# A change to a kernel

A Trainium2 kernel in raw Bass. Each change is traced through the code before it is run; then its result is given, and at the end why.

## The inputs

The reference program's inputs, by name, type and shape:

~~~text
L0_attn_x: float32 [4, 1024, 128]
L0_attn_log_A_diag: float32 [128, 16]
L0_attn_B_w: float32 [16, 128]
L0_attn_C_w: float32 [128, 16]
L0_attn_D_vec: float32 [128]
L0_ffn_ln1_w: float32 [128]
L0_ffn_ln1_b: float32 [128]
L0_ffn_ln2_w: float32 [128]
L0_ffn_ln2_b: float32 [128]
L0_ffn_conv_w: float32 [128, 1, 3]
L0_ffn_attn_w: float32 [128, 384]
L0_ffn_proj_w: float32 [128, 128]
L0_ffn_router_w: float32 [128, 4]
L0_ffn_expert_wv: float32 [4, 128, 1024]
L0_ffn_expert_proj: float32 [4, 512, 128]
~~~

## The kernel

This version passes the check below. Parts that the changes do not touch are left out, as marked.

~~~python
from contextlib import ExitStack
import numpy as np
import concourse.bass as bass
from concourse import mybir
F32 = mybir.dt.float32
BF16 = mybir.dt.bfloat16
U32 = mybir.dt.uint32
ALU = mybir.AluOpType
ACT = mybir.ActivationFunctionType
AX_X = mybir.AxisListType.X
P = 128
NB = 4
T = 1024
D = 128
S = 16
CH = 8
G = D * S // P
# ... lines 18 to 20 left out
KT = T // P
NE = 4
DFF = 512
FT = DFF // P
EPS = 1e-5
# ... lines 26 to 31 stand in the diff
SCALE = float(1.0 / np.sqrt(np.float32(HD)))
VC = 9
VW = 32
C_IDENT, C_MASKQ, C_MASKK = 0, P, 2 * P
C_COS, C_SIN = 3 * P, 3 * P + T
C_DS = C_SIN + T
C_DD = C_DS + S
C_PU = C_DD + 8
C_PI = C_PU + 1
C_CM = C_PI + CH
C_ONE = C_CM + CH
C_LOW = C_ONE + P
C_K = C_LOW + P
# ... lines 45 to 51 stand in the diff
    c[:, C_IDENT:C_IDENT + P] = np.eye(P)
    c[:, C_MASKQ:C_MASKQ + P] = np.where(n[None, :] > n[:, None], MASKED, 0.0)
    c[:, C_MASKK:C_MASKK + P] = np.where(n[:, None] > n[None, :], MASKED, 0.0)
    inv = (1.0 / 10000.0 ** (np.arange(0, HD, 2, dtype=np.float32) / HD)).astype(np.float32)
    freq = np.arange(T, dtype=np.float32)[None, :] * inv[:, None]
    d = n % HD
    c[:, C_COS:C_COS + T] = np.cos(freq)[d % (HD // 2)]
    c[:, C_SIN:C_SIN + T] = np.sin(freq)[d % (HD // 2)] * np.where(d < HD // 2, -1, 1)[:, None]
    c[:, C_DS:C_DS + S] = (n % S)[:, None] == np.arange(S)[None, :]
    c[:, C_DD:C_DD + 8] = (n // S)[:, None] == np.arange(8)[None, :]
    j = n // S
    r = np.arange(CH)
    c[:, C_PU] = -(CH - 1 - j)
    c[:, C_PI:C_PI + CH] = -np.maximum(r[None, :] - j[:, None], 0)
    c[:, C_CM:C_CM + CH] = r[None, :] >= j[:, None]
    c[:, C_ONE:C_ONE + P] = 1.0
    c[:, C_LOW:C_LOW + P] = n[:, None] < n[None, :]
    c[:, C_K:C_K + NB * KT] = P * np.arange(NB * KT)
# ... lines 70 to 75 stand in the diff
        self.eng, self.sem, self.base, self.n = eng, sem, 0, 0
    def done(self, ins):
        ins.then_inc(self.sem, 1)
        self.n += 1
    def sync(self):
        self.eng.wait_ge(self.sem, self.base + self.n)
    def link(self, ins):
        self.done(ins)
        self.sync()
# ... lines 85 to 103 left out
def place(n, heads, i):
    at = heads.index(i)
    per = 4 if n == 128 else 2 if n == 256 else 1
    return at // per, (at % per) * n
def layer_kernel(nc, const, x, log_a, b_w, c_w, d_vec, ln1_w, ln1_b, ln2_w, ln2_b, conv_w,
                 attn_w, proj_w, router_w, expert_wv, expert_proj, out):
    ctx = ExitStack()
    with ctx:
        def sb(name, shape, dt=F32):
            return ctx.enter_context(nc.sbuf_tensor(name, shape, dt))
        def sem(name):
            return ctx.enter_context(nc.semaphore(name))
        cst = sb("cst", [P, C_COS])
        small = sb("small", [P, C_ALL - C_DS])
        def con(at, n):
            return small[:, at - C_DS:at - C_DS + n]
# ... lines 120 to 122 left out
        mask_k = sb("mask_k", [P, P], BF16)
        w_qkv = sb("w_qkv", [P, 3 * D])
        w_rot = sb("w_rot", [P, 2 * D])
        w_proj = sb("w_proj", [P, D])
        w_router = sb("w_router", [P, NE])
        vecs = sb("vecs", [P, 8])
        x1 = sb("x1", [P, NB, CH, D])
        v_all = sb("v_all", [P, NB, KT, NH, VC])
        o_all = sb("o_all", [P, NB, KT, D])
# ... lines 132 to 138 stand in the diff
                self.at = region
            def __call__(self, name, shape, dt=F32):
                size = int(np.prod(shape[1:])) * (2 if dt == BF16 else 4)
                t = nc.alloc_sbuf_tensor_at(name, shape, dt, offset=self.at)
                self.at += -(-size // 64) * 64
                assert self.at <= nc.sbuf_usable_end, (name, self.at)
                return t
        ra = Region()
        cos = ra("cos", [P, T])
# ... lines 148 to 194 left out
        m_part = [rb(f"m_part{j}", [32, P], BF16) for j in range(3)]
        rden = [rb(f"rden{n}", [P, 4, 4]) for n in range(2)]
        w_exp = rb("w_exp", [P, NE, WE])
        rc = Region()
# ... lines 199 to 205 stand in the diff
        hvc = [rc(f"hvc{u}", [P, 4, CH]) for u in range(2)]
        scc = [rc(f"scc{u}", [P, 4, CH]) for u in range(2)]
        lmax = [rc(f"lmax{u}", [P, CH]) for u in range(2)]
        pick = [rc(f"pick{u}", [P, CH, NE]) for u in range(2)]
        left = [rc(f"left{u}", [P, CH]) for u in range(2)]
        rowc = [rc(f"rowc{u}", [P, NE]) for u in range(2)]
        incl = [rc(f"incl{u}", [P, CH, NE]) for u in range(2)]
        offs = [rc(f"offs{u}", [P, NE]) for u in range(2)]
        rank = [rc(f"rank{u}", [P, CH]) for u in range(2)]
        count = rc("count", [P, NE])
        zero8 = rc("zero8", [P, CH])
# ... lines 217 to 222 stand in the diff
        jump_e = rc("jump_e", [P, NE])
        past = rc("past", [P, TILES, NE])
        past_j = rc("past_j", [P, TILES, NE])
# ... lines 226 to 245 stand in the diff
        s_weights = sem("weights_loaded")
        s_experts = sem("experts_loaded")
        s_set_act = sem("setup_act")
        s_set_dve = sem("setup_dve")
# ... lines 250 to 295 left out
        s_on = sem("half_normalised")
# ... lines 297 to 301 left out
        s_acc = [sem(f"acc_started{u}") for u in range(2)]
        s_varc = [sem(f"variance2_ready{u}") for u in range(2)]
        s_sdc = [sem(f"deviation2_ready{u}") for u in range(2)]
        s_zz = [sem(f"zz_ready{u}") for u in range(2)]
# ... lines 306 to 310 left out
        s_rp = [sem(f"ranks_ready{u}") for u in range(2)]
        s_dest = [sem(f"rows_chosen{u}") for u in range(2)]
        s_scat = [sem(f"tokens_scattered{u}") for u in range(2)]
        s_zfree = [sem(f"zz_free{u}") for u in range(2)]
# ... lines 315 to 332 stand in the diff
        block = ctx.enter_context(nc.Block())
# ... lines 334 to 340 stand in the diff
        HALF0 = sum(1 for e in EXPU if e[0] == 0)
        def tile_turn(k, slot):
            if isinstance(k, int):
                return 16 * (k // 4 + 1)
            return 4 * (k - slot) + 16
        @block.sync
        def _(sp):
            for dst, src in (
                (cst[:, :], const[:, 0:C_COS]), (small[:, :], const[:, C_DS:C_ALL]),
# ... lines 350 to 353 left out
            ):
                sp.dma_start(dst, src).then_inc(s_params, 16)
            for u in range(2):
                sp.dma_start(xt[u][:, :, :], x_v[u]).then_inc(s_x[u], 16)
            for dst, src in (
                (w_qkv[:, :], attn_w), (cos[:, :], const[:, C_COS:C_COS + T]),
                (sin[:, :], const[:, C_SIN:C_SIN + T]),
                (w_proj[:, :], proj_w), (w_router[:, :], router_w),
                (vecs[:, 0:1], ln1_w.rearrange("(d o) -> d o", o=1)),
                (vecs[:, 1:2], ln1_b.rearrange("(d o) -> d o", o=1)),
                (vecs[:, 2:3], ln2_w.rearrange("(d o) -> d o", o=1)),
                (vecs[:, 3:4], ln2_b.rearrange("(d o) -> d o", o=1)),
                (vecs[:, 4:7], conv_w.rearrange("c o k -> c (o k)")),
            ):
                sp.dma_start(dst, src).then_inc(s_weights, 16)
# ... lines 369 to 379 stand in the diff
                        for j, s, credit in ((0, s_cast1, 0), (1, s_cast2, 0), (2, s_cast3, CAST3_CREDIT)):
                            sp.wait_ge(s[k], 2 * i + u + 1 + credit)
                            dst = dram[2 * i + u].rearrange("h j d t -> j h d t")[j]
                            sp.dma_start(dst, part[k][j][:, :]
                                         ).then_inc(s_stored[k], 16)
            for k in range(2):
                sp.wait_ge(s_stored[k], 16 * 3 * NB + STORED_CREDIT)
            sp.wait_ge(s_clear, 2)
            def stage(b, g):
                q_g = q_parts[b].rearrange("h j d t -> (j d) h t")[:, 4 * g:4 * g + 4, :]
                k_g = k_parts[b].rearrange("h j d t -> (j d) h t")[:, 4 * g:4 * g + 4, :]
                for i in range(3):
                    sp.dma_start(qs[g][24 * i:24 * i + 24, :, :], q_g).then_inc(s_stage[g], 16)
                    for j in range(3):
                        at = 24 * i + 8 * j
                        sp.dma_start(ks[g][at:at + 8, :, :], k_g[8 * i:8 * i + 8]).then_inc(s_stage[g], 16)
                sp.dma_start(qs[g][96:99, :, :], zero3[:, :].unsqueeze(1).broadcast_to([3, 4, T])
                             ).then_inc(s_stage[g], 16)
            def max_rows(n, g):
                sp.wait_ge(s_mp, n + 1)
                for j in range(3):
                    sp.dma_start(qs[g][96 + j:97 + j, :, :], m_part[j][:, :]).then_inc(s_mrow, 16)
            for g in range(HG):
                stage(0, g)
                if g == 1:
                    for e in range(NE):
                        sp.dma_start(w_exp[:, e, 0:2 * DFF], expert_wv[e]).then_inc(s_experts, 16)
# ... lines 407 to 409 left out
            for g in range(HG):
                if g >= 1:
                    max_rows(g - 1, g - 1)
                if g >= 2:
                    sp.wait_ge(s_es, NEU * (g - 1))
                    stage(1, g - 2)
            with sp.Fori(1, NB - 1) as b:
                for g in range(HG):
                    max_rows(4 * b + g - 1, (g + 3) % 4)
                    sp.wait_ge(s_es, NEU * (4 * b + g - 1))
                    stage(b + 1 if g >= 2 else b, (g + 2) % 4)
            for g in range(HG):
                n = 4 * (NB - 1) + g
                max_rows(n - 1, (g + 3) % 4)
                if g < 2:
# ... lines 425 to 431 stand in the diff
            sp.wait_ge(s_tail, 16 * NE)
# ... lines 433 to 456 stand in the diff
        def _(pe):
            mm = nc.tensor.matmul
            def tp(out_, in_, k=P):
                return nc.tensor.transpose(out_, in_, ident[0:k, 0:k])
            pe.sem_inc(s_mr, MR_CREDIT)
            pe.sem_inc(s_ex, EX_CREDIT)
            for u in range(2):
                pe.sem_inc(s_vc[u], VC_CREDIT)
                pe.sem_inc(s_rope[u], ROPE_CREDIT)
            pe.sem_inc(s_oc, OC_CREDIT)
            for u in range(2):
                pe.sem_inc(s_rp[u], PK_CREDIT)
            pe.wait_ge(s_params, 16 * 8)
            tp(ps[:, 0, 0:S], bw_s[:, :], S).then_inc(s_set_pe, 1)
# ... lines 471 to 474 left out
            tp(ps[:, 2, G:2 * G], cw_g[:, :], G).then_inc(s_set_pe, 1)
# ... lines 476 to 558 left out
            def exp_unit(n, g, idx):
# ... lines 560 to 565 left out
                for h in heads:
                    bank, col = place(nq, heads, h)
                    first = col == 0
# ... lines 569 to 589 left out
            def turn_max(n, par):
                pe.wait_ge(s_mg, n + 1)
                tp(ps[0:32, MISC, 0:P], mx[par][:, :, :].rearrange("p h t -> p (h t)")).then_inc(s_mt, 1)
# ... lines 593 to 597 left out
            def step(mn, mb, mg, en, eg, first_exp=False, last_exp=False):
# ... lines 599 to 605 left out
                for k in range(NEU):
# ... lines 607 to 610 left out
                    if k == 2 and not first_exp:
                        pe.wait_ge(s_on, 2 * en - 1)
                        turn_out(en - 1, 1)
                    if k == 5:
                        if not first_exp:
                            pe.wait_ge(s_on, 2 * en)
# ... lines 617 to 643 left out
            pe.wait_ge(s_on, 2 * 4 * NB - 1)
            turn_out(4 * NB - 1, 1)
            pe.wait_ge(s_on, 2 * 4 * NB)
            pe.wait_ge(s_experts, 16 * 2 * NE)
            with pe.Fori(0, 2) as i:
                for u in range(2):
                    pe.wait_ge(s_oin[u], i + 1)
                    for t in range(KT):
                        last = tp(ps[:, 4 * u + t // 4, (t % 4) * P:(t % 4 + 1) * P], o_in[u][:, t, :])
                    last.then_inc(s_otr[u], 1)
                for u in range(2):
                    pe.wait_ge(s_oca[u], i + 1)
                    for r in range(CH):
                        last = mm(ps[:, 4 * u + 2 + r // 4, (r % 4) * P:(r % 4 + 1) * P],
                                  ocT[u][:, :, r], w_proj[:, :], start=(r % 4 == 0), stop=True,
                                  skip_group_check=True)
                    last.then_inc(s_pj[u], 1)
# ... lines 661 to 667 stand in the diff
                    for r in range(CH):
                        last = mm(ps[:, 4 * u + 2, r * NE:(r + 1) * NE], h2T[u][:, r, :], w_router[:, :],
                                  start=(r == 0), stop=True, skip_group_check=True)
                    last.then_inc(s_lg[u], 1)
                for u in range(2):
                    pe.wait_ge(s_rc[u], i + 1)
                    mm(ps[:, 4 * u + 3, 0:NE], con(C_LOW, P), rowc[u][:, :], start=True, stop=True,
                       skip_group_check=True)
                    mm(ps[:, 4 * u + 3, NE:2 * NE], con(C_ONE, P), rowc[u][:, :], start=False, stop=True,
# ... lines 677 to 719 stand in the diff
        def _(act):
            A = nc.scalar.activation
            for k in range(2):
                act.sem_inc(s_stored[k], STORED_CREDIT)
            act.sem_inc(s_pv, PV_CREDIT)
            act.sem_inc(s_ot, OT_CREDIT)
            act.wait_ge(s_params, 16 * 8)
            A(lg_d[:, :], lg_d[:, :], ACT.Exp)
            A(lg_g[:, :], lg_g[:, :], ACT.Exp).then_inc(s_set_act, 1)
            act.wait_ge(s_set_dve, 2)
            A(pu[:, :], aT[:, :], ACT.Exp, scale=small[:, C_PU - C_DS:C_PU - C_DS + 1])
            for r in range(CH):
                at = C_PI - C_DS + r
# ... lines 733 to 737 left out
            with act.Fori(0, 2) as i:
                for u in range(2):
                    act.wait_ge(s_xtr[u], i + 1)
                    A(xT[u][:, 0:4, :], ps[:, 4 * u, :].rearrange("p (r c) -> p r c", c=P),
                      ACT.Copy).then_inc(s_xTa[u], 1)
                for m in range(2):
                    for u in range(2):
                        act.wait_ge(s_var[u], 2 * i + m + 1)
                        src = mv[u][:, :, 1] if m == 0 else sc[u][:, 3, :]
                        A(sc[u][:, 4 * m, :], src, ACT.Sqrt, bias=eps_t[:, 0:1]).then_inc(s_sd[u], 1)
# ... lines 748 to 755 left out
                for k in range(2):
                    for u in range(2):
# ... lines 758 to 760 left out
                        A(part[k][0][:, :], tq[k][:, :], ACT.Copy).then_inc(s_cast1[k], 1)
                        act.wait_ge(s_rest1[k], m + 1)
                        A(part[k][1][:, :], tr[k][:, :], ACT.Copy).then_inc(s_cast2[k], 1)
# ... lines 764 to 769 left out
            def negate_max(n, first=False):
# ... lines 771 to 773 left out
                A(m_neg[:, :], ps[0:32, 5, 0:P], ACT.Copy, scale=-1.0).then_inc(s_mn, 1)
            def copy_out(n, half):
# ... lines 776 to 778 left out
                A(oT[half][:, :], ps[:, 4, :], ACT.Copy).then_inc(s_oc, 1)
            def exps(n, max_n):
                for k, (half, j, q0, nq, heads) in enumerate(EXPU):
# ... lines 782 to 785 left out
                    if nq == 384:
                        src = ps[:, pair:pair + 2, 0:nq]
                        dst = pT[k % 4][:, 0:w].rearrange("p (h q) -> p h q", h=2)
                    else:
                        src = banks(pair, 2)[:, 0:w]
                        dst = pT[k % 4][:, 0:w]
                    A(dst, src, ACT.Exp, scale=SCALE).then_inc(s_ex, 1)
# ... lines 793 to 805 left out
            with act.Fori(0, 2) as i:
                for u in range(2):
                    act.wait_ge(s_otr[u], i + 1 + OTR_CREDIT)
                    A(ocT[u][:, :, :].rearrange("c p r -> c (p r)"), banks(4 * u, 2), ACT.Copy
                      ).then_inc(s_oca[u], 1)
                for u in range(2):
                    act.wait_ge(s_varc[u], i + 1)
                    A(scc[u][:, 0, :], mvc[u][:, :, 1], ACT.Sqrt, bias=eps_t[:, 0:1]).then_inc(s_sdc[u], 1)
                for u in range(2):
                    act.wait_ge(s_zt[u], i + 1)
                    A(h2T[u][:, :, :].rearrange("c r p -> c (r p)"), banks(4 * u, 2), ACT.Identity,
                      scale=vecs[:, 2:3], bias=vecs[:, 3:4]).then_inc(s_h2[u], 1)
            def turned(k, s2, first=False):
# ... lines 819 to 846 stand in the diff
                    A(scc[u][:, 0, :], mvc[u][:, :, 1], ACT.Sqrt, bias=eps_t[:, 0:1]).then_inc(s_sdc[u], 1)
        @block.vector
        def _(dve):
            V = nc.vector
            chain = Chain(dve, s_dve)
            for k in range(2):
                dve.sem_inc(s_cast3[k], CAST3_CREDIT)
            def merge_halves(to, stats, tmp):
# ... lines 855 to 857 left out
                chain.link(V.tensor_tensor(tmp[:, 2, :], v0, v1, ALU.add))
                V.tensor_scalar(to[:, :, 0], tmp[:, 0, :], 0.5, None, ALU.mult)
                chain.link(V.scalar_tensor_tensor(out=tmp[:, 3, :], in0=tmp[:, 1, :], scalar=0.25,
                                                  in1=tmp[:, 1, :], op0=ALU.mult, op1=ALU.mult))
                return V.scalar_tensor_tensor(out=to[:, :, 1], in0=tmp[:, 2, :], scalar=1.0 / D,
                                              in1=tmp[:, 3, :], op0=ALU.mult, op1=ALU.add)
            V.memset(eps_t[:, :], EPS)
            V.memset(b_pad[:, :], 0.0)
# ... lines 866 to 872 stand in the diff
            V.tensor_copy(mask_k[:, :], cst[:, C_MASKK:C_MASKK + P])
            V.tensor_scalar(diag_d[:, :], ident, dv[:, 0:1], None, ALU.mult)
            V.tensor_copy(c_rep[:, :, :], cw_d[:, :].unsqueeze(1).broadcast_to([P, CH, S]))
            dve.wait_ge(s_set_act, 1)
            V.tensor_scalar(a_rep[:, :, :], lg_d[:, :].unsqueeze(1).broadcast_to([P, CH, S]),
                            RATE_MAX, None, ALU.min)
            chain.link(V.tensor_scalar(lg_g[:, :], lg_g[:, :], RATE_MAX, None, ALU.min))
            V.tensor_tensor(diag_d[:, :], diag_d[:, :], ident, ALU.add).then_inc(s_set_dve, 1)
# ... lines 881 to 896 left out
            for r in range(CH):
                at = C_CM - C_DS + r
# ... lines 899 to 905 left out
            with dve.Fori(0, 2) as i:
# ... lines 907 to 938 left out
                for u in range(2):
                    dve.wait_ge(s_hT[u], i + 1)
                    for k in range(3):
                        if k == 0:
                            ins = V.tensor_scalar(hc[u][:, :], hT[u][:, 0:T], vecs[:, 4:5], None, ALU.mult)
                        else:
                            ins = V.scalar_tensor_tensor(out=hc[u][:, :], in0=hT[u][:, k:T + k],
# ... lines 946 to 960 left out
            for k in range(2):
                dve.wait_ge(s_stored[k], 16 * 3 * NB + STORED_CREDIT)
# ... lines 963 to 982 left out
            def normalise(n, b, eg, half):
# ... lines 984 to 988 left out
                V.tensor_tensor(dst, o[:, :, :, 0:HD], rden[half][:, :, :].unsqueeze(3).broadcast_to([P, 4, 4, HD]),
                                ALU.mult).then_inc(s_on, 1)
# ... lines 991 to 1010 left out
            with dve.Fori(1, NB) as b:
# ... lines 1012 to 1015 left out
                assert chain.n == B_CHAIN, chain.n
            chain.base, chain.n = base + B_CHAIN * (NB - 1), 0
            step(None, None, 4 * NB - 2, NB - 1, 2, NB - 1)
            step(None, None, 4 * NB - 1, NB - 1, 3, NB - 1)
# ... lines 1020 to 1038 stand in the diff
            with dve.Fori(0, 2) as i:
                chain.base, chain.n = base + C_CHAIN * i, 0
                for u in range(2):
                    dve.wait_ge(s_pj[u], i + 1)
                    V.tensor_tensor(x2[u][:, :, :], x1[:, 2 * i + u, :, :],
                                    banks(4 * u + 2, 2).rearrange("p (r d) -> p r d", d=D), ALU.add
# ... lines 1045 to 1053 stand in the diff
                    pk = pick[u]
                    chain.link(V.tensor_reduce(lmax[u][:, :], lg, AX_X, ALU.max))
                    chain.link(V.tensor_tensor(pk[:, :, :], lg, lmax[u][:, :].unsqueeze(2).broadcast_to([P, CH, NE]),
                                               ALU.is_ge))
                    chain.link(V.tensor_scalar(left[u][:, :], pk[:, :, 0], -1.0, 1.0, ALU.mult, ALU.add))
                    for e in range(1, NE):
                        chain.link(V.tensor_tensor(pk[:, :, e], pk[:, :, e], left[u][:, :], ALU.mult))
                        if e < NE - 1:
                            chain.link(V.tensor_tensor(left[u][:, :], left[u][:, :], pk[:, :, e], ALU.subtract))
# ... lines 1063 to 1067 left out
                for u in range(2):
                    dve.wait_ge(s_rp[u], i + 1 + PK_CREDIT)
# ... lines 1070 to 1087 left out
            for e in range(1, NE):
                chain.link(V.tensor_tensor(cum_e[:, e:e + 1], cum_e[:, e:e + 1], cum_e[:, e - 1:e], ALU.add))
            V.tensor_scalar(jump_e[:, :], tiles_e[:, :], -float(P), float(REGION), ALU.mult, ALU.add)
            chain.link(V.tensor_tensor(past[:, :, :], con(C_TI, TILES).unsqueeze(2).broadcast_to([P, TILES, NE]),
                                       cum_e[:, :].unsqueeze(1).broadcast_to([P, TILES, NE]), ALU.is_ge))
            chain.link(V.tensor_tensor(past_j[:, :, :], past[:, :, :],
                                       jump_e[:, :].unsqueeze(1).broadcast_to([P, TILES, NE]), ALU.mult))
            V.tensor_reduce(tile_f[:, 0, :], past[:, :, :], AX_X, ALU.add)
            chain.link(V.tensor_reduce(tile_f[:, 1, :], past_j[:, :, :], AX_X, ALU.add))
# ... lines 1097 to 1125 stand in the diff
            F_CHAIN = 8
            base = chain.base + chain.n
# ... lines 1128 to 1141 stand in the diff
            G_ = nc.gpsimd
            for u in range(2):
# ... lines 1144 to 1149 stand in the diff
            for k in range(2):
                w = w_qkv[:, k * D:(k + 1) * D].rearrange("c (h a d) -> c h a d", a=2, d=HD // 2)
                r = w_rot[:, k * D:(k + 1) * D].rearrange("c (h a d) -> c h a d", a=2, d=HD // 2)
                G_.tensor_copy(r[:, :, 0, :], w[:, :, 1, :])
                G_.tensor_copy(r[:, :, 1, :], w[:, :, 0, :])
            pool.wait_ge(s_set_act, 2)
            G_.tensor_copy(decay[:, :, :], ph[:, CH - 1, :].unsqueeze(2).broadcast_to([P, G, P])
                           ).then_inc(s_pool, 1)
            pool.wait_ge(s_pool, 3)
            G_.memset(decay[:, :, 0:1], 0.0).then_inc(s_set_pool, 1)
            with pool.Fori(0, 2) as i:
# ... lines 1161 to 1165 left out
                for k in range(2):
                    for u in range(2):
                        m = 2 * i + u
                        pool.wait_ge(s_rope[u], 2 * i + k + 1 + ROPE_CREDIT)
                        G_.tensor_tensor(tq[k][:, :], tq[k][:, :], tr[k][:, :], ALU.add).then_inc(s_sum[k], 1)
# ... lines 1171 to 1178 left out
            for k in range(2):
                pool.wait_ge(s_stored[k], 16 * 3 * NB + STORED_CREDIT)
# ... lines 1181 to 1185 left out
            G_.memset(vs[1][:, :, :, :].rearrange("p t h c -> p (t h c)"), 0.0).then_inc(s_clear, 1)
# ... lines 1187 to 1191 left out
            def max_parts(n, first=False):
# ... lines 1193 to 1195 left out
                G_.tensor_tensor(m_part[0][:, :], m_neg[:, :], ones[:, :], ALU.mult).then_inc(s_mpc, 1)
                pool.wait_ge(s_mpc, 3 * n + 1)
                G_.tensor_tensor(m_res[:, :], m_neg[:, :], m_part[0][:, :], ALU.subtract).then_inc(s_mpc, 1)
                pool.wait_ge(s_mpc, 3 * n + 2)
                G_.tensor_tensor(m_part[1][:, :], m_res[:, :], ones[:, :], ALU.mult).then_inc(s_mpc, 1)
                pool.wait_ge(s_mpc, 3 * n + 3)
                G_.tensor_tensor(m_part[2][:, :], m_res[:, :], m_part[1][:, :], ALU.subtract).then_inc(s_mp, 1)
# ... lines 1203 to 1215 left out
            with pool.Fori(0, 2) as i:
                for u in range(2):
                    pool.wait_ge(s_otr[u], i + OTR_CREDIT)
                    pool.wait_ge(s_on, 2 * 4 * NB)
                    G_.tensor_copy(o_in[u][:, :, :], o_all[:, 2 * i + u, :, :]).then_inc(s_oin[u], 1)
                for u in range(2):
                    pool.wait_ge(s_x2[u], i + 1)
                    pool.wait_ge(s_on, 2 * 4 * NB)
                    G_.tensor_tensor(x1[:, 2 * i + u, :, :], x1[:, 2 * i + u, :, :], x2[u][:, :, :], ALU.add
                                     ).then_inc(s_acc[u], 1)
                for u in range(2):
                    pool.wait_ge(s_on, 2 * 4 * NB)
                    pool.wait_ge(s_dest[u], i + 1)
                    for r in range(CH):
                        G_.indirect_dma_start(
                            out=h_sorted, out_offset=bass.IndirectOffsetOnAxis(ap=dest_now[u][:, r:r + 1], axis=0),
                            in_=zz[u][:, r, :], in_offset=None).then_inc(s_scat[u], 16)
                for u in range(2):
                    pool.wait_ge(s_scat[u], 16 * CH * (i + 1))
                    pool.sem_inc(s_zfree[u], 1)
# ... lines 1236 to 1265 stand in the diff
_OUTS = [((NB, T, D), "float32")]
def kernel(**inputs):
    import numpy as _np
    import concourse.bacc as _bacc
    from concourse import mybir as _mybir
# ... lines 1271 to 1283 left out
~~~

## The check

Each version is built for the chip and then run in the instruction-level simulator with its race detector on. The run must end, and the outputs must be finite and agree with the reference within bounds. A version can fail by a data race, a semaphore race, a deadlock, NaN or inf, wrong values, a read of memory that it has not written, or a refusal by the build. The simulator fills memory that was never written with NaN and refuses most reads of bytes that still belong to an earlier tile.

## Change 1, to the kernel above

~~~diff
--- before.py
+++ after.py
@@ -26,6 +26,7 @@
 TILES = NB * KT + NE
 REGION = NB * T + P
 ROWS = NE * REGION + NE * P
+DI = D + 1
 WE = 2 * DFF + FT * D
 MASKED = -1e30
 RATE_MAX = 1e4
@@ -45,7 +46,9 @@
 C_TI = C_K + NB * KT
 C_ER = C_TI + TILES
 C_P = C_ER + NE
-C_ALL = C_P + 1
+C_ID = C_P + 1
+C_IDZ = C_ID + NB * CH
+C_ALL = C_IDZ + 2 * NE
 def constants():
     c = np.zeros((P, C_ALL), np.float32)
     n = np.arange(P)
@@ -70,6 +73,9 @@
     c[:, C_TI:C_TI + TILES] = np.arange(TILES)
     c[:, C_ER:C_ER + NE] = REGION * np.arange(NE) - 1
     c[:, C_P] = n
+    c[:, C_ID:C_ID + NB * CH] = (np.arange(NB)[None, :, None] * T + CH * n[:, None, None]
+                                 + np.arange(CH)[None, None, :]).reshape(P, NB * CH)
+    c[:, C_IDZ:C_IDZ + 2 * NE] = NB * T + n[:, None] + P * np.arange(2 * NE)[None, :]
     return c
 class Chain:
     def __init__(self, eng, sem):
@@ -132,7 +138,6 @@
         eps_t = sb("eps_t", [P, 1])
         ones = sb("ones", [32, P])
         zero3 = sb("zero3", [3, T], BF16)
-        zrow = sb("zrow", [P, D])
         region = nc.sbuf_base + 64 - nc.sbuf_base % 64
         class Region:
             def __init__(self):
@@ -199,7 +204,7 @@
         o_in = [rc(f"o_in{u}", [P, KT, D]) for u in range(2)]
         ocT = [rc(f"ocT{u}", [P, P, CH]) for u in range(2)]
         x2 = [rc(f"x2{u}", [P, CH, D]) for u in range(2)]
-        zz = [rc(f"zz{u}", [P, CH, D]) for u in range(2)]
+        zz = [rc(f"zz{u}", [P, CH, DI]) for u in range(2)]
         h2T = [rc(f"h2T{u}", [P, CH, P]) for u in range(2)]
         stc = [rc(f"stc{u}", [P, CH, 6]) for u in range(2)]
         mvc = [rc(f"mvc{u}", [P, CH, 2]) for u in range(2)]
@@ -217,6 +222,7 @@
         dest = rc("dest", [P, NB, CH], U32)
         dest_now = [rc(f"dest_now{u}", [P, CH], U32) for u in range(2)]
         tail = rc("tail", [P, NE], U32)
+        zrow = rc("zrow", [P, 2 * NE, DI])
         above = rc("above", [P, NE, NB * KT])
         tiles_e = rc("tiles_e", [P, NE])
         cum_e = rc("cum_e", [P, NE])
@@ -226,20 +232,22 @@
         tile_f = rc("tile_f", [P, 2, TILES])
         tile_expert = rc("tile_expert", [P, TILES], U32)
         tile_row = rc("tile_row", [P, TILES], U32)
-        h_row = [rc(f"h_row{k}", [P, D]) for k in range(4)]
+        h_row = [rc(f"h_row{k}", [P, DI]) for k in range(4)]
         hT_t = [rc(f"hT_t{k}", [P, P]) for k in range(2)]
-        w_st = [rc(f"w_st{k}", [P, WE]) for k in range(2)]
-        gate = [rc(f"gate{k}", [P, FT, P]) for k in range(2)]
-        act_v = [rc(f"act_v{k}", [P, FT, P]) for k in range(2)]
+        gate = [rc(f"gate{k}", [P, DFF]) for k in range(2)]
+        act_v = [rc(f"act_v{k}", [P, DFF]) for k in range(2)]
+        act_T = [rc(f"act_T{k}", [P, FT, P]) for k in range(2)]
         y_row = [rc(f"y_row{k}", [P, D]) for k in range(4)]
+        y_id = [rc(f"y_id{k}", [P, 1], U32) for k in range(4)]
+        yg = rc("yg", [P, NB, CH, D])
         assert rc.at <= rb.at - 4 * NE * WE
         ps = ctx.enter_context(nc.psum_tensor("ps", [P, 8, 512], F32))
         def banks(a, n):
             return ps[:, a:a + n, :].rearrange("p a c -> p (a c)")
         q_parts = nc.dram_tensor("q_parts", (NB, NH, 3, HD, T), BF16, kind="Internal").ap()
         k_parts = nc.dram_tensor("k_parts", (NB, NH, 3, HD, T), BF16, kind="Internal").ap()
-        h_sorted = nc.dram_tensor("h_sorted", (ROWS, D), F32, kind="Internal").ap()
-        y_sorted = nc.dram_tensor("y_sorted", (ROWS, D), F32, kind="Internal").ap()
+        h_sorted = nc.dram_tensor("h_sorted", (ROWS, DI), F32, kind="Internal").ap()
+        y_rows = nc.dram_tensor("y_rows", (NB * T + 2 * NE * P, D), F32, kind="Internal").ap()
         x_v = x.rearrange("b (p r) d -> b p r d", r=CH)
         out_v = out.rearrange("b (p r) d -> b p r d", r=CH)
         s_params = sem("params_loaded")
@@ -315,18 +323,21 @@
         s_plan = sem("tiles_planned")
         s_tail = sem("tails_cleared")
         s_zrow = sem("zeros_ready")
+        s_ysc = sem("expert_out_released")
+        s_id = sem("token_numbers_kept")
+        s_aT = sem("activations_transposed")
+        s_aTc = sem("activations_turned")
         s_zero = sem("spare_rows_cleared")
         s_hrow = [sem(f"tokens_loaded{k}") for k in range(4)]
         s_tT = sem("tokens_transposed")
         s_hTt = sem("tokens_turned")
-        s_wst = sem("expert_weights_copied")
         s_gv = sem("gate_value_ready")
         s_sg = sem("gate_silu_ready")
         s_av = sem("activations_ready")
         s_yy = sem("expert_out_ready")
         s_yr = sem("expert_out_copied")
         s_yst = [sem(f"expert_out_stored{k}") for k in range(4)]
-        s_yg = [sem(f"expert_out_gathered{u}") for u in range(2)]
+        s_yg = [sem(f"expert_out_loaded{u}") for u in range(2)]
         s_fin = [sem(f"sum_ready{u}") for u in range(2)]
         s_res = [sem(f"result_ready{u}") for u in range(2)]
         s_out = [sem(f"result_stored{u}") for u in range(2)]
@@ -334,7 +345,7 @@
         VC_CREDIT = ROPE_CREDIT = CAST3_CREDIT = 1
         STORED_CREDIT = 16
         MR_CREDIT, EX_CREDIT, PV_CREDIT, OC_CREDIT, OT_CREDIT = 2, 2, 4, 1, 2
-        OTR_CREDIT, OUT_CREDIT, ZFREE_CREDIT, PK_CREDIT = 1, 16, 1, 1
+        OTR_CREDIT, OUT_CREDIT, ZFREE_CREDIT, PK_CREDIT, RES_CREDIT = 1, 16, 1, 1, 1
         NMU, NEU = len(MAXU), len(EXPU)
         STAGE = 16 * 13
         MROW = 16 * 3
@@ -369,11 +380,6 @@
             for u in range(2):
                 sp.wait_ge(s_xtr[u], 1)
                 sp.dma_start(xt[u][:, :, :], x_v[2 + u]).then_inc(s_x[u], 16)
-            sp.wait_ge(s_zrow, 1)
-            sp.dma_start(h_sorted[NE * REGION:ROWS, :].rearrange("(k p) d -> p k d", p=P),
-                         zrow[:, :].unsqueeze(1).broadcast_to([P, NE, D])).then_inc(s_zero, 16)
-            sp.dma_start(y_sorted.rearrange("(k p) d -> p k d", p=P),
-                         zrow[:, :].unsqueeze(1).broadcast_to([P, ROWS // P, D])).then_inc(s_zero, 16)
             with sp.Fori(0, 2) as i:
                 for k, dram in ((0, q_parts), (1, k_parts)):
                     for u in range(2):
@@ -425,7 +431,10 @@
                     sp.wait_ge(s_es, NEU * (n - 1))
                     stage(NB - 1, g + 2)
             max_rows(4 * NB - 1, 3)
-            sp.wait_ge(s_zero, 16 * 2)
+            sp.wait_ge(s_zrow, 1)
+            sp.dma_start(h_sorted[NE * REGION:ROWS, :].rearrange("(e p) d -> p e d", p=P),
+                         zrow[:, NE:2 * NE, :]).then_inc(s_zero, 16)
+            sp.wait_ge(s_zero, 16)
             sp.wait_ge(s_plan, 1)
             for u in range(2):
                 sp.wait_ge(s_scat[u], 16 * 2 * CH)
@@ -433,24 +442,27 @@
             def load_tile(k, slot, wait=True):
                 if wait:
                     sp.wait_ge(s_tT, k - 3)
+                    sp.wait_ge(s_id, k - 3)
                 row = sp.value_load(tile_row[0:1, bass.ds(k, 1)], min_val=0, max_val=ROWS - P)
                 sp.dma_start(h_row[slot][:, :], h_sorted[bass.ds(row, P), :]).then_inc(s_hrow[slot], 16)
-            def store_tile(k, slot):
-                sp.wait_ge(s_yr, k + 1)
-                row = sp.value_load(tile_row[0:1, bass.ds(k, 1)], min_val=0, max_val=ROWS - P)
-                sp.dma_start(y_sorted[bass.ds(row, P), :], y_row[slot][:, :]).then_inc(s_yst[slot], 16)
             for k in range(4):
                 load_tile(k, k, wait=False)
-            with sp.Fori(0, TILES // 4 - 1) as m:
+            with sp.Fori(1, TILES // 4) as m:
                 for j in range(4):
-                    load_tile(4 * m + 4 + j, j)
-                    store_tile(4 * m + j, j)
-            for j in range(4):
-                store_tile(TILES - 4 + j, j)
+                    load_tile(4 * m + j, j)
+            for k in range(4):
+                sp.wait_ge(s_yst[k], tile_turn(TILES - 4 + k, k))
+            for i in range(2):
+                for u in range(2):
+                    b = 2 * i + u
+                    if i > 0:
+                        sp.wait_ge(s_yg[u], 16 * i)
+                    sp.dma_start(yg[:, b, :, :], y_rows[b * T:(b + 1) * T, :].rearrange("(p r) d -> p r d", r=CH)
+                                 ).then_inc(s_yg[u], 16)
             with sp.Fori(0, 2) as i:
                 for u in range(2):
-                    sp.wait_ge(s_res[u], i + 1)
-                    sp.dma_start(out_v[2 * i + u], zz[u][:, :, :]).then_inc(s_out[u], 16)
+                    sp.wait_ge(s_res[u], i + 1 + RES_CREDIT)
+                    sp.dma_start(out_v[2 * i + u], zz[u][:, :, 0:D]).then_inc(s_out[u], 16)
             for u in range(2):
                 sp.wait_ge(s_out[u], 32 + OUT_CREDIT)
         @block.tensor
@@ -661,7 +673,7 @@
                 for u in range(2):
                     pe.wait_ge(s_zz[u], i + 1)
                     for r in range(CH):
-                        last = tp(ps[:, 4 * u + r // 4, (r % 4) * P:(r % 4 + 1) * P], zz[u][:, r, :])
+                        last = tp(ps[:, 4 * u + r // 4, (r % 4) * P:(r % 4 + 1) * P], zz[u][:, r, 0:D])
                     last.then_inc(s_zt[u], 1)
                 for u in range(2):
                     pe.wait_ge(s_h2[u], i + 1)
@@ -677,43 +689,58 @@
                        skip_group_check=True).then_inc(s_rp[u], 1)
             for u in range(2):
                 pe.wait_ge(s_dest[u], 2)
-            def turn_tile(k, s4, s2):
+            HBANK, YBANK = 6, 7
+            def expert(k):
+                return pe.value_load(tile_expert[0:1, bass.ds(k, 1)], min_val=0, max_val=NE - 1)
+            def turn_tile(k, s4):
                 pe.wait_ge(s_hrow[s4], tile_turn(k, s4))
-                tp(ps[:, 4 + s2, 0:P], h_row[s4][:, :]).then_inc(s_tT, 1)
+                if not isinstance(k, int) or k > 0:
+                    pe.wait_ge(s_hTt, k)
+                tp(ps[:, HBANK, 0:P], h_row[s4][:, 0:D]).then_inc(s_tT, 1)
             def up(k, s2, first=False):
+                e = expert(k)
                 pe.wait_ge(s_hTt, k + 1)
-                pe.wait_ge(s_wst, k + 1)
                 if not first:
                     pe.wait_ge(s_av, k - 1)
                 for v in range(2):
-                    for f in range(FT):
-                        last = mm(ps[:, 2 * s2 + v, f * P:(f + 1) * P], w_st[s2][:, v * DFF + f * P:v * DFF + (f + 1) * P],
-                                  hT_t[s2][:, :], start=(f == 0), stop=True, skip_group_check=True)
-                    last.then_inc(s_gv, 1)
-            def down(k, s2, first=False):
+                    mm(ps[:, 2 * s2 + v, :], hT_t[s2][:, :], w_exp[:, e, v * DFF:(v + 1) * DFF],
+                       start=True, stop=True).then_inc(s_gv, 1)
+            def turn_activations(k, s2, first=False):
                 pe.wait_ge(s_av, k + 1)
                 if not first:
-                    pe.wait_ge(s_yr, k - 1)
+                    pe.wait_ge(s_aTc, k - 1)
                 for f in range(FT):
-                    last = mm(ps[:, 6 + s2, 0:D], act_v[s2][:, f, :], w_st[s2][:, 2 * DFF + f * D:2 * DFF + (f + 1) * D],
+                    last = tp(ps[:, 4 + s2, f * P:(f + 1) * P], act_v[s2][:, f * P:(f + 1) * P])
+                last.then_inc(s_aT, 1)
+            def down(k, s2, first=False):
+                e = expert(k)
+                pe.wait_ge(s_aTc, k + 1)
+                if not first:
+                    pe.wait_ge(s_yr, k)
+                for f in range(FT):
+                    at = 2 * DFF + f * D
+                    last = mm(ps[:, YBANK, 0:D], act_T[s2][:, f, :], w_exp[:, e, at:at + D],
                               start=(f == 0), stop=(f == FT - 1))
                 last.then_inc(s_yy, 1)
-            turn_tile(0, 0, 0)
-            up(0, 0, first=True)
-            turn_tile(1, 1, 1)
-            def work(k, j, start=2):
+            def work(k, j, start=4):
                 up(k, j % 2, first=(start < 2))
-                turn_tile(k + 1, (j + 1) % 4, (j + 1) % 2)
-                down(k - 1, (j + 1) % 2, first=(start < 3))
-            work(1, 1, 1)
-            work(2, 2, 2)
-            work(3, 3, 3)
+                if start > 0:
+                    turn_activations(k - 1, (j + 1) % 2, first=(start < 3))
+                turn_tile(k + 1, (j + 1) % 4)
+                if start > 1:
+                    down(k - 2, j % 2, first=(start < 3))
+            turn_tile(0, 0)
+            for k in range(4):
+                work(k, k, k)
             with pe.Fori(1, TILES // 4 - 1) as m:
                 for j in range(4):
-                    work(4 * m + j, j, 4)
+                    work(4 * m + j, j)
             for j in range(3):
-                work(TILES - 4 + j, j, 4)
+                work(TILES - 4 + j, j)
             up(TILES - 1, 1)
+            turn_activations(TILES - 2, 0)
+            down(TILES - 3, 1)
+            turn_activations(TILES - 1, 1)
             down(TILES - 2, 0)
             down(TILES - 1, 1)
         @block.scalar
@@ -819,28 +846,35 @@
                 act.wait_ge(s_tT, k + 1)
                 if not first:
                     act.wait_ge(s_gv, 2 * (k - 1))
-                A(hT_t[s2][:, :], ps[:, 4 + s2, 0:P], ACT.Identity, scale=vecs[:, 2:3], bias=vecs[:, 3:4]
+                A(hT_t[s2][:, :], ps[:, 6, 0:P], ACT.Identity, scale=vecs[:, 2:3], bias=vecs[:, 3:4]
                   ).then_inc(s_hTt, 1)
             def silu(k, s2, first=False):
                 act.wait_ge(s_gv, 2 * k + 1)
                 if not first:
                     act.wait_ge(s_av, k - 1)
-                A(gate[s2][:, :, :], ps[:, 2 * s2, :].rearrange("p (f t) -> p f t", t=P), ACT.Silu
-                  ).then_inc(s_sg, 1)
+                A(gate[s2][:, :], ps[:, 2 * s2, :], ACT.Silu).then_inc(s_sg, 1)
+            def activations_turned(k, s2, first=False):
+                act.wait_ge(s_aT, k + 1)
+                if not first:
+                    act.wait_ge(s_yy, k - 1)
+                A(act_T[s2][:, :, :].rearrange("p f t -> p (f t)"), ps[:, 4 + s2, :], ACT.Copy
+                  ).then_inc(s_aTc, 1)
+            def work(k, j, start=4):
+                silu(k, j % 2, first=(start < 2))
+                if start > 0:
+                    activations_turned(k - 1, (j + 1) % 2, first=(start < 3))
+                turned(k + 1, (j + 1) % 2, first=(start < 1))
             turned(0, 0, first=True)
-            silu(0, 0, first=True)
-            turned(1, 1, first=True)
-            for k in range(1, 4):
-                silu(k, k % 2, first=(k < 2))
-                turned(k + 1, (k + 1) % 2)
+            for k in range(4):
+                work(k, k, k)
             with act.Fori(1, TILES // 4 - 1) as m:
                 for j in range(4):
-                    silu(4 * m + j, j % 2)
-                    turned(4 * m + j + 1, (j + 1) % 2)
-            for k in range(TILES - 4, TILES):
-                silu(k, k % 2)
-                if k < TILES - 1:
-                    turned(k + 1, (k + 1) % 2)
+                    work(4 * m + j, j)
+            for j in range(3):
+                work(TILES - 4 + j, j)
+            silu(TILES - 1, 1)
+            activations_turned(TILES - 2, 0)
+            activations_turned(TILES - 1, 1)
             with act.Fori(0, 2) as i:
                 for u in range(2):
                     act.wait_ge(s_varc[u], 2 + i + 1)
@@ -866,7 +900,6 @@
             for u in range(2):
                 V.memset(hT[u][:, 0:2], 0.0)
             V.memset(zero3[:, :], 0.0)
-            V.memset(zrow[:, :], 0.0).then_inc(s_zrow, 1)
             dve.wait_ge(s_params, 16 * 8)
             V.tensor_copy(ident_b[:, :], ident)
             V.tensor_copy(mask_q[:, :], cst[:, C_MASKQ:C_MASKQ + P])
@@ -1020,19 +1053,20 @@
             normalise(4 * NB - 1, NB - 1, 3, 1)
             def moments(u, src):
                 for r in range(CH):
-                    last = V.bn_stats(stc[u][:, r, :], src[:, r, :])
+                    last = V.bn_stats(stc[u][:, r, :], src(r))
                 chain.link(last)
                 merge_halves(mvc[u], stc[u], hvc[u]).then_inc(s_varc[u], 1)
-            def normal(u, src, count_, free, signal):
-                dve.wait_ge(s_sdc[u], count_)
-                dve.wait_ge(s_varc[u], count_)
+            def normal(u, src, turn, signal):
+                dve.wait_ge(s_sdc[u], turn)
+                dve.wait_ge(s_varc[u], turn)
                 chain.link(V.reciprocal(scc[u][:, 1, :], scc[u][:, 0, :]))
-                free()
                 for r in range(CH):
-                    last = V.tensor_scalar(zz[u][:, r, :], src[:, r, :], mvc[u][:, r, 0:1],
+                    last = V.tensor_scalar(zz[u][:, r, 0:D], src(r), mvc[u][:, r, 0:1],
                                            scc[u][:, 1, r:r + 1], ALU.subtract, ALU.mult)
                 last.then_inc(signal, 1)
             V.memset(zero8[:, :], 0.0)
+            chain.link(V.memset(zrow[:, :, :], 0.0))
+            V.tensor_copy(zrow[:, :, D:DI].bitcast(U32), con(C_IDZ, 2 * NE).unsqueeze(2)).then_inc(s_zrow, 1)
             chain.link(V.memset(count[:, :], 0.0))
             C_CHAIN = 36
             base = chain.base + chain.n
@@ -1045,9 +1079,12 @@
                                     ).then_inc(s_x2[u], 1)
                 for u in range(2):
                     dve.wait_ge(s_x2[u], i + 1)
-                    moments(u, x2[u])
-                for u in range(2):
-                    normal(u, x2[u], i + 1, lambda: dve.wait_ge(s_zfree[u], i + ZFREE_CREDIT), s_zz[u])
+                    moments(u, lambda r: x2[u][:, r, :])
+                for u in range(2):
+                    dve.wait_ge(s_zfree[u], i + ZFREE_CREDIT)
+                    V.tensor_copy(zz[u][:, :, D:DI].bitcast(U32), con(C_ID, NB * CH).rearrange(
+                        "p (b r o) -> p b r o", r=CH, o=1)[:, 2 * i + u, :, :])
+                    normal(u, lambda r: x2[u][:, r, :], i + 1, s_zz[u])
                 for u in range(2):
                     dve.wait_ge(s_lg[u], i + 1)
                     lg = ps[:, 4 * u + 2, 0:CH * NE].rearrange("p (r e) -> p r e", e=NE)
@@ -1097,29 +1134,34 @@
             V.tensor_scalar(tile_expert[:, :], tile_f[:, 0, :], float(NE - 1), None, ALU.min)
             V.scalar_tensor_tensor(out=tile_row[:, :], in0=con(C_TI, TILES), scalar=float(P), in1=tile_f[:, 1, :],
                                    op0=ALU.mult, op1=ALU.add).then_inc(s_plan, 1)
-            def weigh_values(k, s2):
+            def weigh_values(k, s2, first=False):
                 dve.wait_ge(s_gv, 2 * k + 2)
                 dve.wait_ge(s_sg, k + 1)
-                V.tensor_tensor(act_v[s2][:, :, :], ps[:, 2 * s2 + 1, :].rearrange("p (f t) -> p f t", t=P),
-                                gate[s2][:, :, :], ALU.mult).then_inc(s_av, 1)
+                if not first:
+                    dve.wait_ge(s_aT, k - 1)
+                V.tensor_tensor(act_v[s2][:, :], ps[:, 2 * s2 + 1, :], gate[s2][:, :], ALU.mult
+                                ).then_inc(s_av, 1)
+            def keep_numbers(k, s4, first=False):
+                dve.wait_ge(s_hrow[s4], tile_turn(k, s4))
+                if not first:
+                    dve.wait_ge(s_yst[s4], tile_turn(k, s4) - 16)
+                V.tensor_copy(y_id[s4][:, :], h_row[s4][:, D:DI].bitcast(U32)).then_inc(s_id, 1)
             def copy_y(k, s4, first=False):
                 dve.wait_ge(s_yy, k + 1)
                 if not first:
                     dve.wait_ge(s_yst[s4], tile_turn(k, s4) - 16)
-                V.tensor_copy(y_row[s4][:, :], ps[:, 6 + s4 % 2, 0:D]).then_inc(s_yr, 1)
-            weigh_values(0, 0)
-            for k in range(1, 4):
-                weigh_values(k, k % 2)
-                copy_y(k - 1, k - 1, first=True)
-            weigh_values(4, 0)
-            copy_y(3, 3, first=True)
-            for k in range(5, 8):
-                weigh_values(k, k % 2)
-                copy_y(k - 1, (k - 1) % 4)
+                V.tensor_copy(y_row[s4][:, :], ps[:, 7, 0:D]).then_inc(s_yr, 1)
+            for k in range(8):
+                weigh_values(k, k % 2, first=(k < 2))
+                keep_numbers(k, k % 4, first=(k < 4))
+                if k > 1:
+                    copy_y(k - 2, (k - 2) % 4, first=(k - 2 < 4))
             with dve.Fori(2, TILES // 4) as m:
                 for j in range(4):
                     weigh_values(4 * m + j, j % 2)
-                    copy_y(4 * m + j - 1, (j + 3) % 4)
+                    keep_numbers(4 * m + j, j)
+                    copy_y(4 * m + j - 2, (j + 2) % 4)
+            copy_y(TILES - 2, 2)
             copy_y(TILES - 1, 3)
             for u in range(2):
                 dve.wait_ge(s_acc[u], 2)
@@ -1128,14 +1170,16 @@
             with dve.Fori(0, 2) as i:
                 chain.base, chain.n = base + F_CHAIN * i, 0
                 for u in range(2):
-                    dve.wait_ge(s_yg[u], 16 * CH * (i + 1))
-                    V.tensor_tensor(x2[u][:, :, :], x2[u][:, :, :], x1[:, 2 * i + u, :, :], ALU.add
+                    dve.wait_ge(s_yg[u], 16 * (i + 1))
+                    dve.wait_ge(s_res[u], i + RES_CREDIT)
+                    V.tensor_tensor(x2[u][:, :, :], yg[:, 2 * i + u, :, :], x1[:, 2 * i + u, :, :], ALU.add
                                     ).then_inc(s_fin[u], 1)
                 for u in range(2):
                     dve.wait_ge(s_fin[u], i + 1)
-                    moments(u, x2[u])
-                for u in range(2):
-                    normal(u, x2[u], 2 + i + 1, lambda: dve.wait_ge(s_out[u], 16 * i + OUT_CREDIT), s_res[u])
+                    moments(u, lambda r: x2[u][:, r, :])
+                for u in range(2):
+                    dve.wait_ge(s_out[u], 16 * i + OUT_CREDIT)
+                    normal(u, lambda r: x2[u][:, r, :], 2 + i + 1, s_res[u])
                 assert chain.n == F_CHAIN, chain.n
         @block.gpsimd
         def _(pool):
@@ -1144,6 +1188,7 @@
                 pool.sem_inc(s_otr[u], OTR_CREDIT)
                 pool.sem_inc(s_out[u], OUT_CREDIT)
                 pool.sem_inc(s_zfree[u], ZFREE_CREDIT)
+                pool.sem_inc(s_res[u], RES_CREDIT)
             G_.memset(ones[:, :], 1.0).then_inc(s_pool, 1)
             G_.memset(v_all[:, :, :, :, :].rearrange("p b t h c -> p (b t h c)"), 1.0).then_inc(s_pool, 1)
             pool.wait_ge(s_weights, 16 * 10)
@@ -1236,30 +1281,16 @@
             pool.wait_ge(s_plan, 1)
             for e in range(NE):
                 G_.indirect_dma_start(out=h_sorted, out_offset=bass.IndirectOffsetOnAxis(ap=tail[:, e:e + 1], axis=0),
-                                      in_=zrow[:, :], in_offset=None).then_inc(s_tail, 16)
-            def copy_weights(k, s2, first=False):
-                if not first:
-                    pool.wait_ge(s_yy, k - 1)
-                e = pool.value_load(tile_expert[0:1, bass.ds(k, 1)], min_val=0, max_val=NE - 1)
-                G_.tensor_copy(w_st[s2][:, :], w_exp[:, e, :]).then_inc(s_wst, 1)
-            for k in range(4):
-                copy_weights(k, k % 2, first=(k < 2))
-            with pool.Fori(1, TILES // 4) as m:
+                                      in_=zrow[:, e, :], in_offset=None).then_inc(s_tail, 16)
+            def scatter_tile(k, s4):
+                pool.wait_ge(s_id, k + 1)
+                pool.wait_ge(s_yr, k + 1)
+                pool.sem_inc(s_ysc, 1)
+                G_.indirect_dma_start(out=y_rows, out_offset=bass.IndirectOffsetOnAxis(ap=y_id[s4][:, 0:1], axis=0),
+                                      in_=y_row[s4][:, :], in_offset=None).then_inc(s_yst[s4], 16)
+            with pool.Fori(0, TILES // 4) as m:
                 for j in range(4):
-                    copy_weights(4 * m + j, j % 2)
-            for k in range(4):
-                pool.wait_ge(s_yst[k], tile_turn(TILES - 4 + k, k))
-            for u in range(2):
-                pool.wait_ge(s_acc[u], 2)
-            for i in range(2):
-                for u in range(2):
-                    if i > 0:
-                        pool.wait_ge(s_res[u], i)
-                    for r in range(CH):
-                        G_.indirect_dma_start(
-                            out=x2[u][:, r, :], out_offset=None, in_=y_sorted,
-                            in_offset=bass.IndirectOffsetOnAxis(ap=dest[:, 2 * i + u, r:r + 1], axis=0)
-                        ).then_inc(s_yg[u], 16)
+                    scatter_tile(4 * m + j, j)
 _INS = ["L0_attn_x", "L0_attn_log_A_diag", "L0_attn_B_w", "L0_attn_C_w", "L0_attn_D_vec", "L0_ffn_ln1_w",
         "L0_ffn_ln1_b", "L0_ffn_ln2_w", "L0_ffn_ln2_b", "L0_ffn_conv_w", "L0_ffn_attn_w", "L0_ffn_proj_w",
         "L0_ffn_router_w", "L0_ffn_expert_wv", "L0_ffn_expert_proj"]
~~~

### Trace

1. Hunks in order.
- `DI = D + 1` = 129; constants `C_ID` (32 columns, token numbers) and `C_IDZ` (8 columns, spare numbers 4096 + p + 128·j).
- `zrow` moves from `sb` into region `rc` as [P, 8, 129]; `zz` and `h_row` widen to 129; `w_st` goes; `act_T`, `y_id`, `yg` arrive.
- `y_sorted` becomes `y_rows` (5120 rows); new semaphores `s_ysc`, `s_id`, `s_aT`, `s_aTc`; `RES_CREDIT` on `s_res`.
- SP: early zero fills removed, one late fill of `h_sorted` spare rows; `store_tile` removed; four plain loads into `yg` on `s_yg[u]`.
- PE: banks 0–3 gate/value, 4–5 activation transposes, 6 token transpose, 7 down; `w_exp[:, e, ...]` read at a register index.
- ACT: `activations_turned` added; `turned` reads bank 6.
- DVE: `zrow` memset and numbers, `zz` numbers, `keep_numbers`, `copy_y` from bank 7, final sum from `yg`.
- Pool: `copy_weights` and gathers removed; `scatter_tile` added.

2. Space. Per partition, `w_st` frees 2 × 1536 × 4 = 12288 bytes. Added: `yg` 16384, `act_T` 4096, `zrow` 4160, `y_id` 256, `zz` 128, `h_row` 256, net about +13 KiB. The bound is `rc.at <= rb.at - 4 * NE * WE`; the sizes of `rb` are left out, so the total cannot be formed.

3. `zrow` now aliases `ra`/`rb` bytes. Its memset sits after `normalise(4 * NB - 1, ...)` on DVE, beside the `zero8` and `count` memsets. Which `rb` tensors lie under it is left out. `chain.link` orders the memset before the number copy; `s_zrow` fires on the copy. SP waits `s_zrow >= 1` before the spare fill. The extra link precedes `base = chain.base + chain.n`, so `C_CHAIN = 36` is undisturbed. Does the Pool tail scatter of `zrow[:, e, :]` follow the copy? It waits `s_plan`, which comes far later on DVE behind many chain waits; the Trainium skill, "PSUM — Partial Sum Buffer", gives the Vector queue as strict FIFO. Closed by `pool.wait_ge(s_plan, 1)`.

4. Numbers in `zz`. The copy follows `s_zfree[u] >= i + 1` (credit 1 at i = 0; the Pool increment after `s_scat >= 128` at i = 1). It carries no increment, but `normal` then links the reciprocal and signals `s_zz`; the scatter waits on the later `s_dest`. Column 128 is disjoint from `zz[:, r, 0:D]`. Token number b·1024 + 8p + r matches `"(p r) d -> p r d"` in the `yg` load. The number bits are small uint32 values, not NaN patterns, and only DMAs and a uint32 copy touch them.

5. PE index `e`. `expert(0)` in `up(0)` loads `tile_expert` before its own waits. Is `s_plan` behind it? `turn_tile(0, 0)` comes first and waits `s_hrow[0] >= 16`; SP issued that load after `sp.wait_ge(s_plan, 1)`. `tile_expert` is written one DVE instruction before the one that increments `s_plan`, in queue order. Whether the builder accepts a register offset on the moving operand, the Trainium skill does not say.

6. Banks, TILES = 36. Bank 6: `turn_tile(k)` waits `s_hTt >= k`, the read of tile k−1. Bank 7: `down(k)` waits `s_yr >= k`; `first` holds only at `work(2)`, which is `down(0)`. Banks 4/5: `turn_activations(k)` waits `s_aTc >= k − 1`, skipped for k = 0, 1. `act_T[s2]` waits `s_yy >= k − 1`; `act_v[s2]` waits `s_aT >= k − 1`. `up(k)` waits `s_av >= k − 1`, which covers both the silu and DVE reads of tile k−2. Parities: in `work(5, 1)`, `up(5, 1)`, `turn_activations(4, 0)`, `down(3, 1)`, all k % 2. ACT reads banks 0, 2, 4, 5, 6 and DVE 1, 3, 7, so they share none.

7. Cycle? PE `work(k)`: `up(k)` needs `turned(k)` from ACT `work(k−1)`; `turn_activations(k−1)` needs `weigh_values(k−1)`; `down(k−2)` needs `activations_turned(k−2)` and `copy_y(k−3)`, DVE trip k−1. DVE trip k: `keep_numbers(k)` needs load k, which needs `s_tT, s_id >= k − 3`, and `s_yst` of tile k−4, which needs `copy_y(k−4)` from trip k−2. All point backwards. Tails: PE ends with ups to 35, activation turns 34, 35, downs 33, 34, 35; ACT and DVE match. No deadlock.

8. `s_hrow`, `s_yst`. One DMA per slot is in flight: load k follows `s_tT >= k − 3` and `s_id >= k − 3`; scatter k follows `keep_numbers(k)` and `copy_y(k)`, both behind `s_yst[s4] >= tile_turn − 16`. For k = 35: `tile_turn` = 144, wait 128, eight earlier scatters on slot 3. `s_ysc` is incremented and no printed line waits on it. Scatter targets: tail rows of expert e carry 4096 + 128e + p, and only one tile per expert can reach its tail; spare tiles use `zrow[:, 4:8]`. How spare tiles map to rows depends on left-out lines.

9. `s_yg[u]`. SP waits `s_yst[k] >= 144` for all four slots, then issues b = 0 on `s_yg[0]` and b = 1 on `s_yg[1]`. At i = 1: `sp.wait_ge(s_yg[u], 16 * i)` = 16, then b = 2, 3. Could DVE's `s_yg[u] >= 16` be met by the second load? The Trainium skill, "DMA: Bandwidth & Descriptors", warns of that for two DMAs in flight on one semaphore; here the second is issued only after the first's full 16, so 16 always means batch u landed and 32 both. The old gate on `s_res` is gone, but each batch has its own part of `yg`. Rows 0–4095 of `y_rows` are each written by a scatter, since every token lands in one tile; the removed zero fill is not needed for them.

10. Final `x2[u]`. Old Pool waits `s_acc[u] >= 2` remain on DVE before the loop. i = 0: `s_res >= 1`, the credit, given by Pool long before and with `normal` not yet run. i = 1: `s_res >= 2`, after `normal` read `x2[u]`. SP waits 2, then 3. The lambdas over `u` are called inside the same trip. `zz[u]` rewrites wait `s_out >= 16`, then 32; the second store needs `s_res >= 3`, which follows that wait. At i = 0 the scatters from `zz` ended earlier, through SP's `s_scat` wait and `s_hrow`. `F_CHAIN` counts are unchanged.

11. Layout. `up` yields [token, 512]; its transposes give [feature, token] per f block; `down` contracts over features into [token, D]. Each output is at most 512 fp32, one bank.

12. Weighing. No printed line shows a fault. Open points: the region assert of step 2, the register-indexed PE operand, and whether the detector can separate data-dependent scatters into `y_rows` issued from four slots without mutual waits. The riskiest new access is the `yg` load of scattered rows, closed by `sp.wait_ge(s_yst[k], tile_turn(TILES - 4 + k, k))`. A pass is forecast, with a race on `y_rows` or a build refusal as the alternatives.

Verdict before the run: it passes the check (chance of passing: 57 in 100).

### Result

The version passed the check.

## Why change 1 passed

A near version read memory that it had not written, or went out of bounds:

~~~text
RuntimeError: Attempt to read data for sbuf tensor zrow_171 (id: 144) accessed memory that's potentially conflicting with
  - ks1_110 (line 147, 
~~~

From that version to this one (the hunks that bear on the fault; 9 others are left out):

~~~diff
--- before.py
+++ after.py
@@ -900,5 +901,4 @@
                 V.memset(hT[u][:, 0:2], 0.0)
             V.memset(zero3[:, :], 0.0)
-            V.memset(zrow[:, :], 0.0).then_inc(s_zrow, 1)
             dve.wait_ge(s_params, 16 * 8)
             V.tensor_copy(ident_b[:, :], ident)
@@ -1062,9 +1062,9 @@
                 chain.link(V.reciprocal(scc[u][:, 1, :], scc[u][:, 0, :]))
                 for r in range(CH):
-                    last = V.tensor_scalar(zz[u][:, r, 0:D], src[:, r, :], mvc[u][:, r, 0:1],
+                    last = V.tensor_scalar(zz[u][:, r, 0:D], src(r), mvc[u][:, r, 0:1],
                                            scc[u][:, 1, r:r + 1], ALU.subtract, ALU.mult)
                 last.then_inc(signal, 1)
             V.memset(zero8[:, :], 0.0)
-            V.memset(zrow[:, :, 0:D], 0.0)
+            chain.link(V.memset(zrow[:, :, :], 0.0))
             V.tensor_copy(zrow[:, :, D:DI].bitcast(U32), con(C_IDZ, 2 * NE).unsqueeze(2)).then_inc(s_zrow, 1)
             chain.link(V.memset(count[:, :], 0.0))
~~~

The weakest place is the move of `zrow` from `sb("zrow", [P, D])` to `rc("zrow", [P, 2 * NE, DI])`. Every `Region()` starts at `self.at = region`, so `zrow` now shares bytes with attention tensors; the message names one, `ks1`. The deciding rule comes from the code: `s_zrow >= 1` must mean that `zrow` was written after attention's last use of those bytes.

The near version kept the setup line `V.memset(zrow[:, :], 0.0).then_inc(s_zrow, 1)`. In the original kernel that line was safe, because `zrow` had bytes of its own. With `zrow` in `rc`, `s_zrow` reached 1 at setup, and `ks1` was later written over the bytes of `zrow`. After `max_rows(4 * NB - 1, 3)`, `sp.wait_ge(s_zrow, 1)` passed at once. The reader is likely the spare fill from `zrow[:, NE:2 * NE, :]`, which found bytes still belonging to `ks1`; the message does not name the instruction. On a chip, `ks1` bytes could become `y_id` scatter offsets (not run).

This version drops the setup line. The only printed increment of `s_zrow` is on the number copy after `normalise(4 * NB - 1, NB - 1, 3, 1)`, and `chain.link(V.memset(zrow[:, :, :], 0.0))` finishes the zeros before that copy rewrites column 128.

The trace in hindsight. The forecast was right. Step 3 decided it: alias noted, memset placed after `normalise`, `s_zrow` on the number copy, SP waiting on it. It did not state that the setup increment was removed, and step 12 ranked the `yg` load above `zrow` as riskiest. Steps 2, 3 (tensors under `zrow`; the message names `ks1`) and 8 (spare-tile rows) rested on left-out lines. Steps 3 and 5 took Vector queue order as completion order. In step 3 many later instructions with `chain.link` waits stand between the copy and `s_plan`. In step 5 the order is the starting kernel's own: its `copy_weights` read `tile_expert` behind the same `pool.wait_ge(s_plan, 1)`, and that version passes the check. The pass settles, for the check only, the region assert, the register-indexed `w_exp[:, e, ...]` and the scatters into `y_rows`.

To carry over. When a buffer moves from its own allocation into a region shared with an earlier phase, list every increment of its ready semaphore. Check that the count its reader waits for can be reached only by a write made after the earlier phase's last use of those bytes.
